# A change to a kernel

A Trainium2 kernel in raw Bass. Each change is traced through the code before it is run; then its result is given, and at the end why.

## The inputs

From the reference program:

~~~python
kernel_name = 'mk_adj_resnorm_d4_adj_r2_b6daa0'
~~~

The reference program's inputs, by name, type and shape:

~~~text
x: float32 [32, 256, 384]
adj: bool [32, 256, 256]
L0_gnn_W: float32 [12, 384, 32]
L0_gnn_b: float32 [32]
L0_gnn_w_src: float32 [12, 32, 1]
L0_gnn_w_dst: float32 [12, 32, 1]
L0_gnn_H_w: float32 [384, 384]
L0_gnn_H_b: float32 [384]
L1_gnn_Wq: float32 [384, 384]
L1_gnn_bq: float32 [384]
L1_gnn_Wk: float32 [384, 384]
L1_gnn_bk: float32 [384]
L1_gnn_Wv: float32 [384, 384]
L1_gnn_bv: float32 [384]
L1_gnn_Wf: float32 [384, 384]
L1_gnn_bf: float32 [384]
L2_gnn_Wq: float32 [384, 384]
L2_gnn_bq: float32 [384]
L2_gnn_Wk: float32 [384, 384]
L2_gnn_bk: float32 [384]
L2_gnn_Wv: float32 [384, 384]
L2_gnn_bv: float32 [384]
L2_gnn_Wf: float32 [384, 384]
L2_gnn_bf: float32 [384]
L3_gnn_Wq: float32 [384, 384]
L3_gnn_bq: float32 [384]
L3_gnn_Wk: float32 [384, 384]
L3_gnn_bk: float32 [384]
L3_gnn_Wv: float32 [384, 384]
L3_gnn_bv: float32 [384]
L3_gnn_Wf: float32 [384, 384]
L3_gnn_bf: float32 [384]
~~~

## The kernel

This version passes the check below. Parts that the changes do not touch are left out, as marked.

~~~python
import concourse.bass as bass
from concourse import mybir
from contextlib import ExitStack
F32 = mybir.dt.float32
F32R = mybir.dt.float32r
BF16 = mybir.dt.bfloat16
U8 = mybir.dt.uint8
ALU = mybir.AluOpType
ACT = mybir.ActivationFunctionType
P = 128
B, N, D = 32, 256, 384
NT = N // P
DC = D // P
# ... lines 14 to 17 left out
GAT_HEADS, GAT_DIM = 12, 32
HEADS, HEAD_DIM = 6, 64
LAYERS = 3
# ... lines 21 to 24 left out
def at(per_unit, half, u, n):
    return half * (2 * per_unit) + (u * per_unit + n + START)
# ... lines 27 to 29 left out
def f32(ap):
    return ap.bitcast(F32)
def every_slot(eng, first, slot):
    last = first + (HALVES - 1)
# ... lines 34 to 43 left out
    slot(None, (0, 0), None, (0, 0, 0), opening=True)
    slot((0, 0), (0, 1), None, (0, 0, 0), opening=True)
    for layer in range(LAYERS):
# ... lines 47 to 54 left out
        last, then = first + HALVES - 1, first + HALVES
# ... lines 56 to 66 left out
def product(pe, out, a, b, first=True, last=True):
    pe.matmul(out, a[1], b[0], start=first, stop=False)
    pe.matmul(out, a[0], b[1], start=False, stop=False)
    return pe.matmul(out, a[0], b[0], start=False, stop=last)
def gat_phase(nc, x, adj, y, w, w_sd, b_row, hb_rows, ident_dram, sel_dram, att_w, att_w_stage, att_w_loaded):
# ... lines 72 to 75 left out
    PT_BUFS = 2 * QUAD
    with ExitStack() as ctx:
        def sb(name, shape, dt=F32):
            return ctx.enter_context(nc.sbuf_tensor("g_" + name, shape, dt))
        def sem(name):
            return ctx.enter_context(nc.semaphore("g_" + name))
        x_sb = [sb(f"x{p}", [P, NT, D]) for p in range(2)]
# ... lines 83 to 91 left out
        ident = sb("ident", [P, P])
# ... lines 93 to 97 left out
        xt_hi, xt_lo = sb("xt_hi", [P, DC, N], F32R), sb("xt_lo", [P, DC, N], F32R)
# ... lines 99 to 103 left out
        v_sb = sb("v", [P, 3, NT, N])
# ... lines 105 to 108 left out
        pt_sb = sb("pt_copy", [P, PT_BUFS, NT, N])
# ... lines 110 to 112 left out
        residual = [sb(f"residual{p}", [P, NT, D]) for p in range(2)]
        mix = sb("mix", [P, NT, D])
# ... lines 115 to 121 left out
        cx_ps = ctx.enter_context(nc.psum_tensor("g_cx_ps", [P, 512], F32))
        pj_ps = [ctx.enter_context(nc.psum_tensor(f"g_pj{i}", [P, 512], F32)) for i in range(3)]
# ... lines 124 to 132 left out
        pj_hi = sem("pj_hi")
        hi_copied = sem("hi_copied")
        pj_read = sem("pj_read")
        back_made, back_read = sem("back_made"), sem("back_read")
# ... lines 137 to 146 left out
        X, H, TT, SD, G, LAST = 0, 2, 4, 6, 7, 8
# ... lines 148 to 160 left out
        def pt_slot(u, h):
            return (GAT_HEADS * u + h) % PT_BUFS
# ... lines 163 to 168 left out
        def _(sp):
            def load(half, u):
                s = half * 2 + u
                sp.dma_start(x_sb[u][:, :, :], x[bass.ds(s, 1), :, :].rearrange("o (t p) d -> p (o t) d", p=P)).then_inc(x_loaded[u], 16)
# ... lines 173 to 200 left out
        def _(pool):
            start(pool, z_right_done, mask_ready, x_share, x_used, ctx_bias, summed, rstd_done, var_eps, ln_done)
            pool.memset(half_neg[:, :], -0.5).then_inc(half_ready, 1)
            def make_mask(half, u, prev):
# ... lines 205 to 207 left out
                pool.tensor_scalar(mask[u][:, :, :], adj_sb[u][:, :, :], -1.0, -MASKED_GAT, ALU.add, ALU.mult).then_inc(mask_ready, 1)
# ... lines 209 to 217 left out
            def inverse_std(half, u, eps):
                held(pool, aggr, at(NT, half, u, NT), passed)
                pool.tensor_scalar(var[:, :], mv[:, :, 1], eps, None, ALU.add).then_inc(var_eps, 1)
                pool.wait_ge(var_eps, at(1, half, u, 1))
                pool.tensor_tensor(rstd[:, :], var[:, :], half_neg[:, :], ALU.pow).then_inc(rstd_done, 1)
            def add_bias(half, u):
                for t in range(NT):
                    pool.wait_ge(back_read, at(NT, half, u, t + 1))
                    last = pool.tensor_tensor(cx[:, t, :], cx[:, t, :], b_sb[:, :], ALU.add)
                last.then_inc(ctx_bias, 1)
            def total(half, u):
                held(pool, gated, at(1, half, u, 1), passed)
                pool.tensor_tensor(mix[:, :, :], mix[:, :, :], residual[u][:, :, :], ALU.add).then_inc(summed, 1)
            def share_of_x(half, u):
                pool.wait_ge(summed, at(1, half, u, -1))
                held(pool, gate_done, at(NT, half, u, NT), passed)
                pool.tensor_scalar(residual[u][:, :, :], gate[u][:, :, :], -1.0, 3.0, ALU.mult, ALU.add).then_inc(x_share, 1)
                pool.wait_ge(x_share, at(1, half, u, 1))
                pool.tensor_tensor(residual[u][:, :, :], residual[u][:, :, :], x_sb[u][:, :, :], ALU.mult).then_inc(x_used, 1)
            def layer_norm(half, u):
                pool.wait_ge(stored[u], half * 16 + START)
                held(pool, rstd_done, at(1, half, u, 1), passed)
                for t in range(NT):
                    pool.tensor_scalar(out_sb[u][:, t, :], mix[:, t, :], mv[:, t, 0:1], rstd[:, t:t + 1], ALU.subtract, ALU.mult).then_inc(ln_done, 1)
# ... lines 242 to 259 left out
        def _(act):
            start(act, pj_hi, lrelu, exped, pt_even_read, ctx_read, ctx_exp, gate_done)
            act.wait_ge(consts_loaded, 6 * 16)
            for m in range(2):
                act.activation(w_hi[:, m], w_stage[:, m], ACT.Identity).then_inc(w_hi_done, 1)
            act.activation(sd_hi[:, :, :], sd_stage[:, :, :], ACT.Identity).then_inc(w_hi_done, 1)
            act.activation(hb_hi[:, :], hb_stage[:, :], ACT.Identity).then_inc(w_hi_done, 1)
            act.wait_ge(w_hi_done, 4)
            act.activation(hb[0:32, :], hb_hi[0:32, :], ACT.Identity)
            act.activation(hb[64:P, :], hb_hi[64:P, :], ACT.Identity)
            act.activation(ones[:, :], hb_stage[:, 0:P], ACT.Identity, scale=0.0, bias=1.0).then_inc(hb_ready, 1)
            def relu(half, u, h):
                act.wait_ge(scores, at(GAT_HEADS, half, u, h + 1))
                act.wait_ge(exped, at(GAT_HEADS, half, u, h - 2))
                act.activation(v_sb[:, h % 3], z_ps[h % 2][:, :, :], ACT.Relu, scale=-0.8).then_inc(lrelu, 1)
            def exp(half, u, h):
                act.wait_ge(maxed, at(GAT_HEADS, half, u, h + 1))
                act.wait_ge(transposed, at(GAT_HEADS // 2, half, u, h // 2 - 1))
                for t in range(NT):
                    last = act.activation(exps[:, h % 4, t, :], v_sb[:, h % 3, t, :], ACT.Exp, scale=-1.0,
                                          bias=nmax[:, u, h, t:t + 1], accum_out=sums[:, u, h, t:t + 1])
                last.then_inc(exped, 1)
            def even_pt(half, u, pair):
                act.wait_ge(transposed, at(GAT_HEADS // 2, half, u, pair + 1))
                act.wait_ge(contexts, at(GROUPS, half, u, pair // 2 - 1))
                act.activation(pt_sb[:, pt_slot(u, 2 * pair)], pt_ps[0][:, :, :], ACT.Identity).then_inc(pt_even_read, 1)
            def state(half, u, t, prev):
                ps = pj_bank(H + t)
                act.wait_ge(pj_made, step(half, u, H + t) + 1)
                act.activation(th[:, t, :], ps[:, 0:D], ACT.Tanh)
                if prev:
                    act.wait_ge(contexts, at(GROUPS, *prev, GROUPS))
                act.activation(h_sb[u][:, t, :], ps[:, 0:D], ACT.Identity).then_inc(pj_hi, 1)
            def high_sd(half, u):
                ps = pj_bank(SD)
                act.wait_ge(pj_made, step(half, u, SD) + 1)
                act.activation(z_left[u][SRC, :], ps[SRC, 0:N], ACT.Identity)
                act.activation(s_dst[u][DST, :], ps[DST, 0:N], ACT.Identity).then_inc(pj_hi, 1)
            def copy_ct(half, u, g):
                act.wait_ge(contexts, at(GROUPS, half, u, g + 1))
                act.wait_ge(back_made, at(NT, half, u, -NT))
                act.activation(ct[u][:, g, :], cx_ps[:, 0:N], ACT.Identity).then_inc(ctx_read, 1)
# ... lines 302 to 310 left out
            def slot(cur, nxt, prev):
# ... lines 312 to 315 left out
                if prev:
                    even_pt(*prev, 5)
                if cur:
                    exp(*cur, 0)
                    relu(*cur, 2)
                    relu(*cur, 3)
                    exp(*cur, 1)
                if nxt:
                    state(*nxt, 0, prev)
                if cur:
                    exp(*cur, 2)
                    even_pt(*cur, 0)
# ... lines 328 to 331 left out
                if cur:
                    exp(*cur, 3)
                if nxt:
                    state(*nxt, 1, prev)
                if cur:
                    relu(*cur, 6)
                    exp(*cur, 4)
                    even_pt(*cur, 1)
                    relu(*cur, 7)
                    exp(*cur, 5)
                if cur:
                    exp(*cur, 6)
                    relu(*cur, 8)
                    exp(*cur, 7)
                    relu(*cur, 9)
                    even_pt(*cur, 2)
# ... lines 348 to 353 left out
                if cur:
                    exp(*cur, 8)
                    even_pt(*cur, 3)
                    relu(*cur, 10)
                    relu(*cur, 11)
                    exp(*cur, 9)
                if cur:
                    exp(*cur, 10)
                    exp(*cur, 11)
                    even_pt(*cur, 4)
# ... lines 364 to 369 left out
        def _(dve):
            start(dve, pj_read, hi_copied, back_read, maxed, inverted, pt_odd_read, ctx_min, elu_done, gated, bn, aggr)
            dve.wait_ge(consts_loaded, 6 * 16)
            dve.tensor_copy(ident_r[:, :], ident[:, :])
            for p in range(2):
                for part, rows in ((z_left, DST), (s_dst, SRC)):
                    last = dve.tensor_scalar(part[p][rows, :], ident[rows, 0:1].to_broadcast([HALF, N]), 0.0, 1.0, ALU.mult, ALU.add)
            last.then_inc(consts_ready, 1)
            for m in range(2):
                dve.wait_ge(w_hi_done, m + 1)
                dve.tensor_tensor(w_lo[:, m], w_stage[:, m], f32(w_hi[:, m]), ALU.subtract).then_inc(w_split, 1)
            dve.wait_ge(w_hi_done, 3)
            dve.tensor_tensor(sd_lo[:, :, :], sd_stage[:, :, :], f32(sd_hi[:, :, :]), ALU.subtract).then_inc(w_split, 1)
            dve.wait_ge(w_hi_done, 4)
            dve.tensor_tensor(hb[32:64, :], hb_stage[32:64, :], f32(hb_hi[32:64, :]), ALU.subtract).then_inc(w_split, 1)
            def lo_of_step(half, u, k):
                ps = pj_bank(k)
                if k in COPY_STEPS:
                    hi, lo, first = (xt_hi, xt_lo, X) if k < H else (tt_hi, tt_lo, TT)
                    cols = slice((k - first) * P, (k - first + 1) * P)
                    src = ps[:, 0:D].rearrange("p (c n) -> p c n", c=DC)
                    dve.wait_ge(pj_made, step(half, u, k) + 1)
                    dve.tensor_copy(hi[:, :, cols], src).then_inc(hi_copied, 1)
                    dve.wait_ge(hi_copied, at(len(COPY_STEPS), half, u, COPY_STEPS[k]))
                    dve.tensor_tensor(lo[:, :, cols], src, f32(hi[:, :, cols]), ALU.subtract).then_inc(pj_read, 1)
                    return
                dve.wait_ge(pj_hi, at(len(HI_STEPS), half, u, HI_STEPS[SD]))
                for part, q in ((z_left, 3), (s_dst, 1)):
                    rows = slice(32 * q, 32 * q + 32)
                    last = dve.tensor_tensor(part[u][rows, :], ps[rows, 0:N], f32(part[u][rows, :]), ALU.subtract)
                last.then_inc(pj_read, 1)
# ... lines 401 to 403 left out
            def divide(half, u, t):
                dve.wait_ge(inverted, at(1, half, u, 1))
                dve.wait_ge(back_made, at(NT, half, u, t + 1))
                dve.tensor_tensor(cx[:, t, :].rearrange("p (h e) -> p h e", e=GAT_DIM),
                                  back_bank(t)[:, 0:D].rearrange("p (h e) -> p h e", e=GAT_DIM),
                                  recs[:, u, :, t].unsqueeze(2).to_broadcast([P, GAT_HEADS, GAT_DIM]), ALU.mult).then_inc(back_read, 1)
# ... lines 410 to 412 left out
            def elu_and_gate(half, u):
                dve.wait_ge(ctx_exp, at(1, half, u, 1))
                dve.scalar_tensor_tensor(cx[:, :, :], ce[:, :, :], -1.0, cx[:, :, :], ALU.add, ALU.max).then_inc(elu_done, 1)
                dve.wait_ge(elu_done, at(1, half, u, 1))
                dve.wait_ge(ln_done, at(NT, half, u, 0))
                dve.scalar_tensor_tensor(mix[:, :, :], gate[u][:, :, :], 1.0, cx[:, :, :], ALU.add, ALU.mult).then_inc(gated, 1)
            def statistics(half, u):
                dve.wait_ge(summed, at(1, half, u, 1))
                for t in range(NT):
                    dve.bn_stats(stats[:, t, :], mix[:, t, :]).then_inc(bn, 1)
# ... lines 423 to 425 left out
            def maximum(half, u, h):
                held(dve, lrelu, at(GAT_HEADS, half, u, h + 1), passed)
                for t in range(NT):
                    last = dve.tensor_tensor_reduce(
                        out=v_sb[:, h % 3, t, :], in0=z_ps[h % 2][:, t, :], in1=v_sb[:, h % 3, t, :], scale=-1.0,
                        scalar=BIG, op0=ALU.add, op1=ALU.min, accum_out=nmax[:, u, h, t:t + 1])
                last.then_inc(maxed, 1)
            def odd_pt(half, u, pair):
                dve.wait_ge(transposed, at(GAT_HEADS // 2, half, u, pair + 1))
                dve.wait_ge(contexts, at(GROUPS, half, u, pair // 2 - 1))
                dve.tensor_copy(pt_sb[:, pt_slot(u, 2 * pair + 1)], pt_ps[1][:, :, :]).then_inc(pt_odd_read, 1)
            def slot(cur, nxt, prev):
                if nxt:
                    lo_of_step(*nxt, X)
# ... lines 440 to 442 left out
                if nxt:
                    lo_of_step(*nxt, X + 1)
                if prev:
                    odd_pt(*prev, 5)
                    invert(*prev)
                if cur:
                    maximum(*cur, 2)
                    maximum(*cur, 3)
                    odd_pt(*cur, 0)
# ... lines 452 to 456 left out
                if cur:
                    maximum(*cur, 6)
                    odd_pt(*cur, 1)
# ... lines 460 to 471 left out
                if cur:
                    odd_pt(*cur, 2)
# ... lines 474 to 476 left out
                if cur:
                    odd_pt(*cur, 3)
# ... lines 479 to 485 left out
                if cur:
                    odd_pt(*cur, 4)
            every_slot(dve, 0, slot)
        @block.tensor
        def _(pe):
            start(pe, pj_made, back_made, scores, transposed, contexts)
            def transpose_x(half, u, t):
                if t == 0:
                    pe.wait_ge(pj_read, reads(half, u, SD) - len(READ_STEPS))
                    pe.wait_ge(x_loaded[u], half * 32 + 32)
                else:
                    pe.wait_ge(gate_done, at(NT, half, u, -1))
                for c in range(DC):
                    last = pe.transpose(pj_bank(X + t)[:, c * P:(c + 1) * P], x_sb[u][:, t, c * P:(c + 1) * P], ident[:, :])
                last.then_inc(pj_made, 1)
            def make_state(half, u, t):
                pe.wait_ge(pj_read, reads(half, u, X + t))
                rows = slice(t * P, (t + 1) * P)
                for c in range(DC):
                    last = product(pe, pj_bank(H + t)[:, 0:D], (xt_hi[:, c, rows], xt_lo[:, c, rows]), (w_hi[:, 0, c, :], w_lo[:, 0, c, :]),
                                   first=c == 0, last=c == DC - 1)
                last.then_inc(pj_made, 1)
            def transpose_state(half, u, t):
                pe.wait_ge(pj_hi, at(len(HI_STEPS), half, u, HI_STEPS[H + 1]))
                if t == 1:
                    pe.wait_ge(gate_done, at(NT, half, u, 0))
                    pe.wait_ge(back_read, at(NT, half, u, 1 - 2 * NT))
                for c in range(DC):
                    last = pe.transpose(pj_bank(TT + t)[:, c * P:(c + 1) * P], th[:, t, c * P:(c + 1) * P], ident[:, :])
                last.then_inc(pj_made, 1)
            def make_sd(half, u):
                pe.wait_ge(pj_read, reads(half, u, TT + 1))
                pe.wait_ge(back_read, at(NT, half, u, -NT))
                for c in range(DC):
                    last = product(pe, pj_bank(SD)[:, 0:N], (sd_hi[:, c, :], sd_lo[:, c, :]), (tt_hi[:, c, :], tt_lo[:, c, :]),
                                   first=c == 0, last=c == DC - 1)
                last.then_inc(pj_made, 1)
            def make_gate(half, u, t, chunks):
                if 0 in chunks:
                    pe.wait_ge(pj_read, reads(half, u, TT + t))
                out = pj_bank(LAST if t else G)[:, 0:D]
                rows = slice(t * P, (t + 1) * P)
                for c in chunks:
                    product(pe, out, (xt_hi[:, c, rows], xt_lo[:, c, rows]), (w_hi[:, 1, c, :], w_lo[:, 1, c, :]), first=c == 0, last=False)
                if DC - 1 in chunks:
                    pe.matmul(out, ones[:, :], hb[:, :], start=False, stop=True).then_inc(pj_made, 1)
            def make_back(half, u, t, cur, nxt):
                if t == 0:
                    pe.wait_ge(ctx_read, at(GROUPS, half, u, GROUPS))
                    pe.wait_ge(gate_done, at(NT, *(cur or (half, u)), NT))
                if nxt and t == 1:
                    pe.wait_ge(pj_hi, at(len(HI_STEPS), *nxt, HI_STEPS[H]))
                if not nxt:
                    pe.wait_ge(back_read, at(NT, half, u, 0))
                for g in range(GROUPS):
                    last = pe.transpose(back_bank(t)[:, g * P:(g + 1) * P], ct[u][:, g, t * P:(t + 1) * P], ident[:, :])
                last.then_inc(back_made, 1)
# ... lines 543 to 552 left out
            def pair_of_transposes(half, u, pair):
                for i in range(2):
# ... lines 555 to 557 left out
                    for t in range(NT):
                        for kt in range(NT):
                            last = pe.transpose(pt_ps[i][:, kt, t * P:(t + 1) * P], exps[:, h % 4, t, kt * P:(kt + 1) * P], ident[:, :])
                last.then_inc(transposed, 1)
            def four_contexts(half, u, g):
# ... lines 563 to 566 left out
                for kt in range(NT):
                    for i in range(QUAD):
                        h = first + i
                        cols = slice(h * GAT_DIM, (h + 1) * GAT_DIM)
                        last = pe.matmul(cx_ps[i * GAT_DIM:(i + 1) * GAT_DIM, 0:N], h_sb[u][:, kt, cols], pt_sb[:, pt_slot(u, h), kt, :],
                                         start=kt == 0, stop=kt == NT - 1)
                last.then_inc(contexts, 1)
            def slot(cur, nxt, prev):
# ... lines 575 to 600 left out
                if prev:
                    make_back(*prev, 0, cur, nxt)
# ... lines 603 to 606 left out
                if prev:
                    make_back(*prev, 1, cur, nxt)
# ... lines 609 to 637 left out
def attention_phase(nc, y, adj, w, b_col, b_row, ident_dram, w_stage, w_loaded):
    STEPS = 7
    Q, K, V, O = range(4)
    PT_BUFS = 4
    with ExitStack() as ctx:
        def sb(name, shape, dt=F32):
            return ctx.enter_context(nc.sbuf_tensor("a_" + name, shape, dt))
        def sem(name):
            return ctx.enter_context(nc.semaphore("a_" + name))
        x_sb = [sb(f"x{p}", [P, NT, D]) for p in range(2)]
# ... lines 648 to 651 left out
        bc, br = sb("bc", [P, LAYERS, 3, DC]), sb("br", [P, LAYERS, D])
        ident = sb("ident", [P, P])
        half_neg = sb("half_neg", [P, NT])
        xt_hi, xt_lo = sb("xt_hi", [P, DC, N], F32R), sb("xt_lo", [P, DC, N], F32R)
# ... lines 656 to 658 left out
        v_sb = [sb(f"v{p}", [P, NT, D]) for p in range(2)]
# ... lines 660 to 664 left out
        pt_sb = sb("pt_copy", [P, PT_BUFS, NT, N])
        ct_hi = [sb(f"ct_hi{p}", [P, DC, N], F32R) for p in range(2)]
        ct_lo = [sb(f"ct_lo{p}", [P, DC, N], F32R) for p in range(2)]
        residual = [sb(f"residual{p}", [P, NT, D]) for p in range(2)]
        mix = sb("mix", [P, NT, D])
        stats = sb("stats", [P, NT, 6])
        mv = sb("mv", [P, NT, 2])
        var = sb("var", [P, NT])
        rstd = sb("rstd", [P, NT])
# ... lines 674 to 681 stand in the diff
        ident_loaded, bias_loaded = sem("ident_loaded"), sem("bias_loaded")
        half_ready = sem("half_ready")
        w_hi_done, w_split = sem("w_hi_done"), sem("w_split")
        mask_ready, x_biased = sem("mask_ready"), sem("x_biased")
        k_lo_zeroed, owned, moved = sem("k_lo_zeroed"), sem("owned"), [sem(f"moved{c}") for c in range(DC)]
        pj_made = sem("pj_made")
        pj_hi = sem("pj_hi")
        pj_read = sem("pj_read")
        v_read = sem("v_read")
        back_made, back_read = sem("back_made"), sem("back_read")
# ... lines 692 to 697 left out
        ct_hi_done, ct_split = sem("ct_hi_done"), sem("ct_split")
        bn, aggr, var_eps, rstd_done, ln_done = sem("bn"), sem("aggr"), sem("var_eps"), sem("rstd_done"), sem("ln_done")
        X, QK, VS = (0, 1), (2, 4, 6), (3, 5)
        HI_STEPS = len(X) + len(QK)
        BANK_ORDER = ("x0", "x1", "qk0", "v0", "qk1", "v1", "qk2", "back0", "back1")
        def step(half, u, k):
# ... lines 704 to 711 stand in the diff
            return (HEADS * u + h) % PT_BUFS
        K_HI, Q_LO, Q_HI = range(3)
        STACK_K, STACK_Q = range(2)
        def split_slot(u, c):
            return split[(u + c) % 2]
        def moves_of(half, u, samples_back=0):
# ... lines 718 to 720 left out
        def rows_of(s):
            return slice(s * HEAD_DIM, (s + 1) * HEAD_DIM)
        def samples(half, u):
            return y[bass.ds(half * 2 + u, 1), :, :].rearrange("o (t p) d -> p (o t) d", p=P)
        block = ctx.enter_context(nc.Block())
        @block.sync
        def _(sp):
            def load(pair, u):
                sp.dma_start(x_sb[u][:, :, :], samples(pair, u)).then_inc(x_loaded[u], 16)
# ... lines 730 to 739 left out
            def move(half, u, c):
                held(sp, pj_read, split_of(half, u, QK[c]), passed)
                held(sp, scores, scored(half, u, c), passed)
                for s in range(2):
                    sp.dma_start(f32(stack[rows_of(1 - s), c, s, :, :]), f32(split_slot(u, c)[rows_of(s), K_HI:Q_LO + 1, :])).then_inc(moved[c], 16)
# ... lines 745 to 764 left out
            sp.dma_start(ident[:, :], ident_dram).then_inc(ident_loaded, 16)
            load(0, 0)
            for layer in range(LAYERS):
                sp.dma_start(bc[:, layer, :, :], b_col[layer:layer + 1, :, :].rearrange("o p n -> p (o n)").rearrange("p (m c) -> p m c", m=3)).then_inc(bias_loaded, 16)
# ... lines 769 to 782 left out
        def _(pool):
# ... lines 784 to 787 left out
            def make_mask(half, u, prev):
# ... lines 789 to 791 left out
                pool.tensor_scalar(mask[u][:, :, :], adj_sb[u][:, :, :], -1.0, -NEG * HEAD_DIM ** 0.5, ALU.add, ALU.mult).then_inc(mask_ready, 1)
            def add_output_bias(half, u, layer):
                pool.wait_ge(pj_made, step(half, u, X[1]))
                pool.wait_ge(back_read, at(NT, half, u, -NT))
                for t in range(NT):
                    last = pool.tensor_tensor(residual[u][:, t, :], x_sb[u][:, t, :], br[:, layer, :], ALU.add)
                last.then_inc(x_biased, 1)
            def inverse_std(half, u, eps):
                held(pool, aggr, at(NT, half, u, NT), passed)
                pool.tensor_scalar(var[:, :], mv[:, :, 1], eps, None, ALU.add).then_inc(var_eps, 1)
                pool.wait_ge(var_eps, at(1, half, u, 1))
                pool.tensor_tensor(rstd[:, :], var[:, :], half_neg[:, :], ALU.pow).then_inc(rstd_done, 1)
            def layer_norm(half, u):
                pool.wait_ge(stored[u], half * 16 + START)
                held(pool, rstd_done, at(1, half, u, 1), passed)
                for t in range(NT):
                    pool.tensor_scalar(out_sb[u][:, t, :], mix[:, t, :], mv[:, t, 0:1], rstd[:, t:t + 1], ALU.subtract, ALU.mult).then_inc(ln_done, 1)
            def split_weights(layer, part):
# ... lines 810 to 812 left out
                for m in (2 * part, 2 * part + 1):
                    pool.tensor_copy(w_hi[layer % 2][:, m], w_stage[:, m]).then_inc(w_hi_done, 1)
                    held(pool, w_hi_done, 4 * layer + m + 1, passed)
                    pool.tensor_tensor(w_lo[layer % 2][:, m], w_stage[:, m], f32(w_hi[layer % 2][:, m]), ALU.subtract).then_inc(w_split, 1)
            def slot(cur, nxt, prev, layers, opening=False, part=None):
                if nxt:
                    make_mask(*nxt, prev)
                if part is not None and layers[1] + 1 < LAYERS:
                    split_weights(layers[1] + 1, part)
# ... lines 822 to 826 left out
            pool.wait_ge(bias_loaded, LAYERS * 32)
            every_slot_of_all_layers(pool, slot)
        @block.scalar
        def _(act):
            start(act, pj_hi, owned, v_read, exped, pt_even_read, ct_hi_done)
# ... lines 832 to 846 stand in the diff
                act.wait_ge(scores, scored(half, u, c))
                for s in range(2):
                    last = act.activation(stack[rows_of(s), c, s, :, :], f32(split_slot(u, c)[rows_of(s), K_HI:Q_HI + 1:2, :]), ACT.Identity)
                last.then_inc(owned, 1)
            def exp(half, u, h):
                act.wait_ge(maxed, at(HEADS, half, u, h + 1))
                act.wait_ge(transposed, at(HEADS, half, u, h - 3))
                for t in range(NT):
                    last = act.activation(probs[:, (HEADS * u + h) % 4, t, :], logits[:, h % 2, t, :], ACT.Exp, scale=-1.0,
                                          bias=nmax[:, u, h, t:t + 1], accum_out=sums[:, u, h, t:t + 1])
                last.then_inc(exped, 1)
            def even_pt(half, u, c):
                act.wait_ge(transposed, at(HEADS, half, u, 2 * c + 1))
                act.wait_ge(contexts, at(DC, half, u, c - 1))
                act.activation(pt_sb[:, pt_slot(u, 2 * c)], pt_ps[0][:, :, :], ACT.Identity).then_inc(pt_even_read, 1)
# ... lines 862 to 909 stand in the diff
            act.wait_ge(bias_loaded, LAYERS * 32)
            every_slot_of_all_layers(act, slot)
        @block.vector
        def _(dve):
            start(dve, pj_read, back_read, maxed, inverted, normed, pt_odd_read, ct_split, bn, aggr)
# ... lines 915 to 925 stand in the diff
                    last = dve.scalar_tensor_tensor(k_lo[rows, c, s, :], ps[rows, K * N:(K + 1) * N], bc[rows, layer, K, c:c + 1],
                                                    f32(parts[rows, K_HI, :]), ALU.add, ALU.subtract)
                last.then_inc(pj_read, 1)
            def mask_and_max(half, u, h):
                if h == 0:
                    dve.wait_ge(mask_ready, at(1, half, u, 1))
                dve.wait_ge(scores, at(HEADS, half, u, h + 1))
                held(dve, exped, at(HEADS, half, u, h - 1), passed)
                for t in range(NT):
                    last = dve.tensor_tensor_reduce(
                        out=logits[:, h % 2, t, :], in0=s_ps[h % 2][:, t, :], in1=mask[u][:, t, :], scale=-HEAD_DIM ** -0.5,
                        scalar=BIG, op0=ALU.add, op1=ALU.min, accum_out=nmax[:, u, h, t:t + 1])
                last.then_inc(maxed, 1)
            def odd_pt(half, u, c):
                dve.wait_ge(transposed, at(HEADS, half, u, 2 * c + 2))
                dve.wait_ge(contexts, at(DC, half, u, c - 1))
# ... lines 942 to 948 stand in the diff
                dve.reciprocal(recs[:, u, h, :], sums[:, u, h, :]).then_inc(inverted, 1)
                dve.wait_ge(inverted, at(HEADS, half, u, h + 1))
                for t in range(NT):
                    last = dve.tensor_scalar(probs[:, (HEADS * u + h) % 4, t, :], probs[:, (HEADS * u + h) % 4, t, :], recs[:, u, h, t:t + 1], None, ALU.mult)
                last.then_inc(normed, 1)
            def add_back(half, u, t):
# ... lines 955 to 961 stand in the diff
                    dve.bn_stats(stats[:, t, :], mix[:, t, :]).then_inc(bn, 1)
                for t in range(NT):
                    held(dve, bn, at(NT, half, u, t + 1), passed)
# ... lines 965 to 1011 stand in the diff
                dve.tensor_tensor(w_lo[0][:, m], w_stage[:, m], f32(w_hi[0][:, m]), ALU.subtract).then_inc(w_split, 1)
            dve.wait_ge(bias_loaded, LAYERS * 32)
            dve.wait_ge(k_lo_zeroed, 1)
            every_slot_of_all_layers(dve, slot)
# ... lines 1016 to 1063 stand in the diff
                pe.wait_ge(maxed, at(HEADS, half, u, 2 * c))
                pe.wait_ge(pj_read, split_of(half, u, QK[c]))
                pe.wait_ge(owned, at(DC, half, u, c + 1))
                pe.wait_ge(moved[c], moves_of(half, u))
                for s in range(2):
                    for t in range(NT):
                        queries = stack[:, c, s, STACK_Q, t * P:(t + 1) * P]
                        pe.matmul(s_ps[s][:, t, :], queries, k_lo[:, c, s, :], start=True, stop=False)
                        last = pe.matmul(s_ps[s][:, t, :], queries, stack[:, c, s, STACK_K, :], start=False, stop=True)
                    last.then_inc(scores, 1)
            def pair_of_transposes(half, u, c):
                for h in (2 * c, 2 * c + 1):
                    i = (HEADS * u + h) % 4
                    pe.wait_ge(normed, at(HEADS, half, u, h + 1))
                    pe.wait_ge(pt_read[h % 2], evictions(half, u, h - 2))
                    for t in range(NT):
                        for kt in range(NT):
                            last = pe.transpose(pt_ps[h % 2][:, kt, t * P:(t + 1) * P], probs[:, i, t, kt * P:(kt + 1) * P], ident[:, :])
                    last.then_inc(transposed, 1)
            def pair_of_contexts(half, u, c):
# ... lines 1084 to 1129 stand in the diff
def load_att_weights(sp, w, layer, w_stage, w_loaded):
    sp.dma_start(w_stage[:, :, :, :], w[bass.ds(layer, 1), :, :].rearrange("o p n -> p (o n)").rearrange("p (m c n) -> p m c n", m=4, c=DC)).then_inc(w_loaded, 16)
def build(nc, x, adj, gat_w, gat_sd, gat_b, gat_hb, att_w, att_b_col, att_b_row, ident, sel, y):
    with ExitStack() as ctx:
        w_stage = ctx.enter_context(nc.sbuf_tensor("w_stage", [P, 4, DC, D], F32))
        w_loaded = ctx.enter_context(nc.semaphore("w_loaded"))
        gat_phase(nc, x, adj, y, gat_w, gat_sd, gat_b, gat_hb, ident, sel, att_w, w_stage, w_loaded)
        attention_phase(nc, y, adj, att_w, att_b_col, att_b_row, ident, w_stage, w_loaded)
def kernel(**inputs):
# ... lines 1139 to 1146 left out
    for h in range(GAT_HEADS):
        rows = slice(h * GAT_DIM, (h + 1) * GAT_DIM)
        for q, name in enumerate(("L0_gnn_w_dst", "L0_gnn_w_dst", "L0_gnn_w_src", "L0_gnn_w_src")):
            w_sd[rows, 32 * q + h] = a[name][h, :, 0]
# ... lines 1151 to 1155 left out
    arrays = {
# ... lines 1157 to 1165 left out
        "ident": np.eye(P, dtype=np.float32),
# ... lines 1167 to 1174 left out
~~~

## The check

Each version is built for the chip and then run in the instruction-level simulator with its race detector on. The run must end, and the outputs must be finite and agree with the reference within bounds. A version can fail by a data race, a semaphore race, a deadlock, NaN or inf, wrong values, a read of memory that it has not written, or a refusal by the build. The simulator fills memory that was never written with NaN and refuses most reads of bytes that still belong to an earlier tile.

## Change 1, to the kernel above

~~~diff
--- before.py
+++ after.py
@@ -674,8 +674,8 @@
         out_sb = [sb(f"out{p}", [P, NT, D]) for p in range(2)]
         s_ps = [ctx.enter_context(nc.psum_tensor(f"a_s{i}", [P, NT, N], F32)) for i in range(2)]
         pt_ps = [ctx.enter_context(nc.psum_tensor(f"a_pt{i}", [P, NT, N], F32)) for i in range(2)]
-        cx_ps = [ctx.enter_context(nc.psum_tensor(f"a_cx{i}", [P, 512], F32)) for i in range(2)]
-        pj_ps = [ctx.enter_context(nc.psum_tensor(f"a_pj{i}", [P, 512], F32)) for i in range(2)]
+        cx_ps = ctx.enter_context(nc.psum_tensor("a_cx", [P, 512], F32))
+        pj_ps = [ctx.enter_context(nc.psum_tensor(f"a_pj{i}", [P, 512], F32)) for i in range(3)]
         passed = sem("passed")
         x_loaded = [sem(f"x_loaded{p}") for p in range(2)]
         stored = [sem(f"stored{p}") for p in range(2)]
@@ -704,8 +704,8 @@
             return at(STEPS, half, u, k + 1)
         def split_of(half, u, k):
             return at(HI_STEPS, half, u, (X + QK).index(k) + 1)
-        def bank(u, what):
-            return pj_ps[(u + BANK_ORDER.index(what)) % 2]
+        def bank(what):
+            return pj_ps[BANK_ORDER.index(what) % 3]
         def evictions(half, u, h):
             return at(HEADS // 2, half, u, h // 2 + 1)
         def pt_slot(u, h):
@@ -832,15 +832,15 @@
             def copy_v(half, u, t):
                 act.wait_ge(pj_made, step(half, u, VS[t]))
                 act.wait_ge(contexts, at(DC, half, u, -DC))
-                act.activation(v_sb[u][:, t, :], bank(u, f"v{t}")[:, 0:D], ACT.Identity).then_inc(v_read, 1)
+                act.activation(v_sb[u][:, t, :], bank(f"v{t}")[:, 0:D], ACT.Identity).then_inc(v_read, 1)
             def high_xt(half, u, t):
                 act.wait_ge(pj_made, step(half, u, X[t]))
-                act.activation(xt_hi[:, :, t * P:(t + 1) * P], bank(u, f"x{t}")[:, 0:D].rearrange("p (c n) -> p c n", c=DC), ACT.Identity).then_inc(pj_hi, 1)
+                act.activation(xt_hi[:, :, t * P:(t + 1) * P], bank(f"x{t}")[:, 0:D].rearrange("p (c n) -> p c n", c=DC), ACT.Identity).then_inc(pj_hi, 1)
             def high_qk(half, u, c, layer):
                 act.wait_ge(pj_made, step(half, u, QK[c]))
                 act.wait_ge(moved[(c + 1) % DC], moves_of(half, u, 0 if c == DC - 1 else 1))
                 for m, part in ((Q, Q_HI), (K, K_HI)):
-                    last = act.activation(split_slot(u, c)[:, part, :], bank(u, f"qk{c}")[:, m * N:(m + 1) * N], ACT.Identity, bias=bc[:, layer, m, c:c + 1])
+                    last = act.activation(split_slot(u, c)[:, part, :], bank(f"qk{c}")[:, m * N:(m + 1) * N], ACT.Identity, bias=bc[:, layer, m, c:c + 1])
                 last.then_inc(pj_hi, 1)
             def own_rows(half, u, c):
                 act.wait_ge(pj_hi, split_of(half, u, QK[c]))
@@ -862,48 +862,47 @@
             def high_ct(half, u, c, layer):
                 act.wait_ge(contexts, at(DC, half, u, c + 1))
                 act.wait_ge(back_made, at(NT, half, u, -NT))
-                act.activation(ct_hi[u][:, c, :], cx_ps[(DC * u + c) % 2][:, 0:N], ACT.Identity, bias=bc[:, layer, V, c:c + 1]).then_inc(ct_hi_done, 1)
+                act.activation(ct_hi[u][:, c, :], cx_ps[:, 0:N], ACT.Identity, bias=bc[:, layer, V, c:c + 1]).then_inc(ct_hi_done, 1)
             def slot(cur, nxt, prev, layers, opening=False, part=None):
                 cur_layer, nxt_layer, prev_layer = layers
                 if prev:
-                    even_pt(*prev, 1)
-                if cur:
-                    own_rows(*cur, 1)
-                if prev:
                     high_ct(*prev, 0, prev_layer)
                 if nxt:
                     high_xt(*nxt, 0)
                     high_xt(*nxt, 1)
                 if cur:
-                    own_rows(*cur, 2)
+                    own_rows(*cur, 1)
                 if prev:
                     even_pt(*prev, 2)
                     high_ct(*prev, 1, prev_layer)
+                if cur:
+                    exp(*cur, 0)
                 if nxt:
                     high_qk(*nxt, 0, nxt_layer)
                 if cur:
-                    exp(*cur, 0)
                     exp(*cur, 1)
+                    own_rows(*cur, 2)
+                    exp(*cur, 2)
+                if nxt:
+                    high_qk(*nxt, 1, nxt_layer)
+                if cur:
+                    exp(*cur, 3)
+                if nxt:
+                    copy_v(*nxt, 0)
+                if prev:
+                    high_ct(*prev, 2, prev_layer)
                 if nxt:
                     own_rows(*nxt, 0)
                 if cur:
-                    exp(*cur, 2)
-                if nxt:
-                    high_qk(*nxt, 1, nxt_layer)
-                    copy_v(*nxt, 0)
-                if cur:
-                    exp(*cur, 3)
                     even_pt(*cur, 0)
+                if cur:
+                    exp(*cur, 4)
                 if nxt:
                     copy_v(*nxt, 1)
-                if prev:
-                    high_ct(*prev, 2, prev_layer)
-                if cur:
-                    exp(*cur, 4)
-                if nxt:
                     high_qk(*nxt, 2, nxt_layer)
                 if cur:
                     exp(*cur, 5)
+                    even_pt(*cur, 1)
             act.wait_ge(w_loaded, 16)
             for m in range(4):
                 act.activation(w_hi[0][:, m], w_stage[:, m], ACT.Identity).then_inc(w_hi_done, 1)
@@ -915,11 +914,11 @@
             def low_xt(half, u, t):
                 dve.wait_ge(pj_hi, split_of(half, u, X[t]))
                 cols = slice(t * P, (t + 1) * P)
-                dve.tensor_tensor(xt_lo[:, :, cols], bank(u, f"x{t}")[:, 0:D].rearrange("p (c n) -> p c n", c=DC), f32(xt_hi[:, :, cols]), ALU.subtract).then_inc(pj_read, 1)
+                dve.tensor_tensor(xt_lo[:, :, cols], bank(f"x{t}")[:, 0:D].rearrange("p (c n) -> p c n", c=DC), f32(xt_hi[:, :, cols]), ALU.subtract).then_inc(pj_read, 1)
             def low_qk(half, u, c, layer):
                 dve.wait_ge(pj_hi, split_of(half, u, QK[c]))
                 dve.wait_ge(scores, scored(half, u, c))
-                parts, ps = split_slot(u, c), bank(u, f"qk{c}")
+                parts, ps = split_slot(u, c), bank(f"qk{c}")
                 dve.scalar_tensor_tensor(parts[:, Q_LO, :], ps[:, Q * N:(Q + 1) * N], bc[:, layer, Q, c:c + 1], f32(parts[:, Q_HI, :]), ALU.add, ALU.subtract)
                 for s in range(2):
                     rows = rows_of(s)
@@ -942,7 +941,7 @@
                 dve.tensor_copy(pt_sb[:, pt_slot(u, 2 * c + 1)], pt_ps[1][:, :, :]).then_inc(pt_odd_read, 1)
             def low_ct(half, u, c, layer):
                 dve.wait_ge(ct_hi_done, at(DC, half, u, c + 1))
-                dve.scalar_tensor_tensor(ct_lo[u][:, c, :], cx_ps[(DC * u + c) % 2][:, 0:N], bc[:, layer, V, c:c + 1], f32(ct_hi[u][:, c, :]),
+                dve.scalar_tensor_tensor(ct_lo[u][:, c, :], cx_ps[:, 0:N], bc[:, layer, V, c:c + 1], f32(ct_hi[u][:, c, :]),
                                          ALU.add, ALU.subtract).then_inc(ct_split, 1)
             def normalise(half, u, h):
                 dve.wait_ge(exped, at(HEADS, half, u, h + 1))
@@ -955,7 +954,7 @@
                 dve.wait_ge(x_biased, at(1, half, u, 1))
                 dve.wait_ge(ln_done, at(NT, half, u, 0))
                 dve.wait_ge(back_made, at(NT, half, u, t + 1))
-                dve.tensor_tensor(mix[:, t, :], bank(u, f"back{t}")[:, 0:D], residual[u][:, t, :], ALU.add).then_inc(back_read, 1)
+                dve.tensor_tensor(mix[:, t, :], bank(f"back{t}")[:, 0:D], residual[u][:, t, :], ALU.add).then_inc(back_read, 1)
             def statistics(half, u):
                 for t in range(NT):
                     dve.wait_ge(back_read, at(NT, half, u, t + 1))
@@ -965,47 +964,46 @@
                     dve.bn_aggr(mv[:, t, :], stats[:, t, :]).then_inc(aggr, 1)
             def slot(cur, nxt, prev, layers, opening=False, part=None):
                 cur_layer, nxt_layer, prev_layer = layers
+                if prev:
+                    low_ct(*prev, 0, prev_layer)
+                    normalise(*prev, 5)
                 if nxt:
                     low_xt(*nxt, 0)
                     low_xt(*nxt, 1)
-                if prev:
-                    low_ct(*prev, 0, prev_layer)
-                    odd_pt(*prev, 2)
                 if cur:
                     mask_and_max(*cur, 0)
                     mask_and_max(*cur, 1)
+                if prev:
+                    low_ct(*prev, 1, prev_layer)
+                    odd_pt(*prev, 2)
+                if cur:
+                    mask_and_max(*cur, 2)
+                    normalise(*cur, 0)
+                    mask_and_max(*cur, 3)
                 if nxt:
                     low_qk(*nxt, 0, nxt_layer)
                 if cur:
-                    normalise(*cur, 0)
-                    mask_and_max(*cur, 2)
                     normalise(*cur, 1)
-                    mask_and_max(*cur, 3)
+                if nxt:
+                    low_qk(*nxt, 1, nxt_layer)
+                if cur:
+                    mask_and_max(*cur, 4)
                     normalise(*cur, 2)
                 if prev:
-                    low_ct(*prev, 1, prev_layer)
-                if nxt:
-                    low_qk(*nxt, 1, nxt_layer)
+                    low_ct(*prev, 2, prev_layer)
                 if cur:
                     normalise(*cur, 3)
-                    mask_and_max(*cur, 4)
                     odd_pt(*cur, 0)
-                if prev:
-                    low_ct(*prev, 2, prev_layer)
-                if cur:
                     mask_and_max(*cur, 5)
                     normalise(*cur, 4)
                 if nxt:
                     low_qk(*nxt, 2, nxt_layer)
-                if cur:
-                    normalise(*cur, 5)
                 if prev:
                     add_back(*prev, 0)
-                if cur:
-                    odd_pt(*cur, 1)
-                if prev:
                     add_back(*prev, 1)
                     statistics(*prev)
+                if cur:
+                    odd_pt(*cur, 1)
             dve.wait_ge(w_loaded, 16)
             for m in range(4):
                 dve.wait_ge(w_hi_done, m + 1)
@@ -1016,48 +1014,52 @@
         @block.tensor
         def _(pe):
             def transpose_x(half, u, t, opening):
-                if opening:
-                    pe.wait_ge(v_read, at(NT, half, u, 0))
+                if t == 0:
                     pe.wait_ge(pj_read, at(HI_STEPS, half, u, 0))
-                pe.wait_ge(back_read, at(NT, half, u, t + 1 - 3 * NT))
-                if t == 0:
                     pe.wait_ge(x_loaded[u], half * 32 + 32)
+                else:
+                    pe.wait_ge(back_read, at(NT, half, u, 1 - 3 * NT))
                 for c in range(DC):
-                    last = pe.transpose(bank(u, f"x{t}")[:, c * P:(c + 1) * P], x_sb[u][:, t, c * P:(c + 1) * P], ident[:, :])
+                    last = pe.transpose(bank(f"x{t}")[:, c * P:(c + 1) * P], x_sb[u][:, t, c * P:(c + 1) * P], ident[:, :])
                 last.then_inc(pj_made, 1)
-            def make_qk(half, u, chunk, layer):
+            def make_qk(half, u, chunk, layer, opening):
                 if chunk == 0:
                     pe.wait_ge(w_split, 4 * layer + 4)
-                pe.wait_ge(pj_read, split_of(half, u, X[1] if chunk == 0 else QK[chunk - 1]))
+                    if opening:
+                        pe.wait_ge(v_read, at(NT, half, u, 0))
+                    pe.wait_ge(back_read, at(NT, half, u, -2 * NT))
+                    pe.wait_ge(pj_read, split_of(half, u, X[1]))
+                elif chunk == 2:
+                    pe.wait_ge(v_read, at(NT, half, u, 1))
                 hi, lo = w_hi[layer % 2], w_lo[layer % 2]
                 cols = slice(chunk * P, (chunk + 1) * P)
                 for m in (Q, K):
                     for c in range(DC):
-                        last = product(pe, bank(u, f"qk{chunk}")[:, m * N:(m + 1) * N], (hi[:, m, c, cols], lo[:, m, c, cols]), (xt_hi[:, c, :], xt_lo[:, c, :]),
+                        last = product(pe, bank(f"qk{chunk}")[:, m * N:(m + 1) * N], (hi[:, m, c, cols], lo[:, m, c, cols]), (xt_hi[:, c, :], xt_lo[:, c, :]),
                                        first=c == 0, last=c == DC - 1)
                 last.then_inc(pj_made, 1)
             def make_v(half, u, t, layer):
                 if t == 1:
-                    pe.wait_ge(v_read, at(NT, half, u, 1))
+                    pe.wait_ge(pj_read, split_of(half, u, QK[0]))
                 hi, lo = w_hi[layer % 2], w_lo[layer % 2]
                 rows = slice(t * P, (t + 1) * P)
                 for c in range(DC):
-                    last = product(pe, bank(u, f"v{t}")[:, 0:D], (xt_hi[:, c, rows], xt_lo[:, c, rows]), (hi[:, V, c, :], lo[:, V, c, :]),
+                    last = product(pe, bank(f"v{t}")[:, 0:D], (xt_hi[:, c, rows], xt_lo[:, c, rows]), (hi[:, V, c, :], lo[:, V, c, :]),
                                    first=c == 0, last=c == DC - 1)
                 last.then_inc(pj_made, 1)
             def make_back(half, u, t, nxt, layer):
                 if t == 0:
                     pe.wait_ge(ct_split, at(DC, half, u, DC))
                 if nxt and t == 0:
+                    pe.wait_ge(pj_read, split_of(*nxt, QK[1]))
+                elif nxt:
                     pe.wait_ge(v_read, at(NT, *nxt, NT))
-                elif nxt:
-                    pe.wait_ge(pj_read, split_of(*nxt, QK[2]))
                 elif t == 0:
                     pe.wait_ge(back_read, at(NT, half, u, 0))
                 hi, lo = w_hi[layer % 2], w_lo[layer % 2]
                 rows = slice(t * P, (t + 1) * P)
                 for c in range(DC):
-                    last = product(pe, bank(u, f"back{t}")[:, 0:D], (ct_hi[u][:, c, rows], ct_lo[u][:, c, rows]), (hi[:, O, c, :], lo[:, O, c, :]),
+                    last = product(pe, bank(f"back{t}")[:, 0:D], (ct_hi[u][:, c, rows], ct_lo[u][:, c, rows]), (hi[:, O, c, :], lo[:, O, c, :]),
                                    first=c == 0, last=c == DC - 1)
                 last.then_inc(back_made, 1)
             def pair_of_scores(half, u, c):
@@ -1084,46 +1086,47 @@
                 pe.wait_ge(pt_even_read, evictions(half, u, 2 * c))
                 pe.wait_ge(pt_odd_read, evictions(half, u, 2 * c + 1))
                 pe.wait_ge(v_read, at(NT, half, u, NT))
-                pe.wait_ge(ct_split, at(DC, half, u, c - 1))
+                pe.wait_ge(ct_split, at(DC, half, u, c))
                 for kt in range(NT):
                     for s in range(2):
                         h = 2 * c + s
-                        last = pe.matmul(cx_ps[(DC * u + c) % 2][rows_of(s), 0:N], v_sb[u][:, kt, h * HEAD_DIM:(h + 1) * HEAD_DIM], pt_sb[:, pt_slot(u, h), kt, :],
+                        last = pe.matmul(cx_ps[rows_of(s), 0:N], v_sb[u][:, kt, h * HEAD_DIM:(h + 1) * HEAD_DIM], pt_sb[:, pt_slot(u, h), kt, :],
                                          start=kt == 0, stop=kt == NT - 1)
                 last.then_inc(contexts, 1)
             def slot(cur, nxt, prev, layers, opening=False, part=None):
                 _, nxt_layer, prev_layer = layers
+                if nxt:
+                    transpose_x(*nxt, 0, opening)
                 if prev:
                     pair_of_contexts(*prev, 0)
                 if nxt:
-                    transpose_x(*nxt, 0, opening)
                     transpose_x(*nxt, 1, opening)
+                if cur:
+                    pair_of_scores(*cur, 0)
                 if prev:
                     pair_of_contexts(*prev, 1)
                     pair_of_transposes(*prev, 2)
                 if nxt:
-                    make_qk(*nxt, 0, nxt_layer)
+                    make_qk(*nxt, 0, nxt_layer, opening)
+                if cur:
+                    pair_of_scores(*cur, 1)
+                if nxt:
                     make_v(*nxt, 0, nxt_layer)
-                if cur:
-                    pair_of_scores(*cur, 1)
-                if nxt:
-                    make_qk(*nxt, 1, nxt_layer)
+                    make_qk(*nxt, 1, nxt_layer, opening)
+                if cur:
+                    pair_of_scores(*cur, 2)
                 if prev:
                     pair_of_contexts(*prev, 2)
                 if cur:
                     pair_of_transposes(*cur, 0)
-                    pair_of_scores(*cur, 2)
                 if nxt:
                     make_v(*nxt, 1, nxt_layer)
-                    make_qk(*nxt, 2, nxt_layer)
+                    make_qk(*nxt, 2, nxt_layer, opening)
+                if prev:
+                    make_back(*prev, 0, nxt, prev_layer)
+                    make_back(*prev, 1, nxt, prev_layer)
                 if cur:
                     pair_of_transposes(*cur, 1)
-                if prev:
-                    make_back(*prev, 0, nxt, prev_layer)
-                if nxt:
-                    pair_of_scores(*nxt, 0)
-                if prev:
-                    make_back(*prev, 1, nxt, prev_layer)
             start(pe, pj_made, back_made, scores, transposed, contexts)
             pe.wait_ge(ident_loaded, 16)
             every_slot_of_all_layers(pe, slot)
~~~

### Trace

1. Hunks in order.
- Allocation: `cx_ps` shrinks from two tiles to one; `pj_ps` grows from two to three.
- `bank(what)` becomes `BANK_ORDER.index(what) % 3`, without `u`.
- ACT `copy_v`, `high_xt`, `high_qk` and `high_ct` take the new names.
- ACT `slot` is reordered: `own_rows`, `even_pt(1)`, `high_ct(2)`, `copy_v`.
- DVE `low_xt`, `low_qk`, `low_ct` and `add_back` take the new names.
- DVE `slot` is reordered; `normalise(5)` moves to the next slot.
- PE `transpose_x`, `make_qk`, `make_v`, `make_back` get new waits on `pj_read`, `back_read`, `v_read`.
- `pair_of_contexts` waits `ct_split` at `c` instead of `c - 1`.
- PE `slot` is reordered; `pair_of_scores(0)` moves into the next slot.

2. PSUM space: s 2, pt 2, cx 1, pj 3 tiles, each 2 KiB per partition, are 8 banks, exactly the PSUM page's count in the Trainium skill. It fits. No printed use indexes `cx_ps` as a list, and no printed `bank(u, ...)` call survives.

3. Bank map: bank 0 holds x0, v0, qk2; bank 1 holds x1, qk1, back0; bank 2 holds qk0, v1, back1. PE makes x0, x1, qk0, v0, qk1, v1, qk2, back0, back1, which agrees with `QK = (2, 4, 6)` and `VS = (3, 5)`. Let nxt = s, cur = s-1, prev = s-2.

4. Is each steady refill guarded?
- x0 follows qk2(s-1): `pj_read, at(HI_STEPS, half, u, 0)`, and DVE's read itself waits on ACT's `pj_hi`.
- x1 follows back0(s-3): `1 - 3 * NT` gives 2s-5 = 2(s-3)+1. Exact.
- qk0 follows back1(s-3): `-2 * NT` gives 2s-4. Exact.
- v0 follows x0 and qk1 follows x1: the `split_of(half, u, X[1])` wait in `make_qk` 0 covers both.
- v1 follows qk0: `split_of(half, u, QK[0])`.
- qk2 follows v0: `v_read, at(NT, half, u, 1)`.
- back0 follows qk1: `split_of(*nxt, QK[1])`.
- back1 follows v1: `v_read, at(NT, *nxt, NT)`.

5. Edges. In sample (0,1)'s slot there was no earlier back, so bank 2 still holds v1 of (0,0); `opening` adds `v_read` at 0. Bank 1 holds qk1 of (0,0), closed by `pj_read` at 0. Sample (1,0) comes after a slot with no prev, so bank 2 holds v1 of (0,1). If its slot is not opening, `back_read` at 4-4 is already met. Is that a race? `transpose_x` 0 waits for `low_qk(2)` of (0,1), which waits for `high_qk(2)`, issued on ACT after `copy_v(1)`. The PSUM page calls ScalarE's queue strict FIFO, and this code already marks several activations by an increment on the last, as in `exp`. The chain orders it. Without nxt, both backs follow backs of the preceding sample, and `back_read, at(NT, half, u, 0)` covers both.

6. Single `cx_ps`: contexts c waits for c splits of this sample; c=0 needs all three of the preceding one. `low_ct` itself waits on `ct_hi_done`, so both readers are finished. The two matmul halves start at partitions 0 and 64, in different quadrants, so their `start` flags do not clear each other.

7. `split` slots: qk(s,0) reuses the slot of qk(s-1,1). `own_rows(cur,1)` precedes `high_qk(nxt,0)`, which waits `moved[1]` for one sample back. `own_rows(cur,2)` now follows `high_qk(nxt,0)`; does that overwrite its input? Slots (u+0)%2 and (1-u+2)%2 differ, and it precedes `high_qk(nxt,1)`, which shares its slot. `own_rows(nxt,0)` precedes `high_qk(nxt,2)`. The moves wait for `pj_read`, so DVE's reads are covered too.

8. Other buffers. `probs`: exp(cur,0) needs prev heads 0..2 transposed; exp(cur,2) and (cur,3) need heads 4 and 5, given by `pair_of_transposes(*prev, 2)` early in the slot. `pt_sb`: `even_pt(cur,0)` reuses slots of prev pair 1 and waits for contexts through pair 1. `logits`: `held(dve, exped, h - 1)` stands. `v_sb[u]`: `-DC` demands all contexts of s-2. `xt_hi`: overwritten only after x0(s) is made, behind all qk and v matmuls of s-1 on PE, whose matmuls complete in order.

9. Count order per semaphore. `pj_hi` and `pj_read` run x0, x1, qk0, qk1, qk2. `owned` runs cur 1, cur 2, nxt 0. `normed` runs prev 5, then cur 0..4. `transposed`, `contexts` and `scores` stay sequential. `pt_odd_read` runs prev 2, cur 0, cur 1. No count crosses another.

10. Deadlock, first part of a middle slot. PE contexts(prev,0) lets ACT `high_ct(0)` run, then DVE `low_ct(0)` and `normalise(prev,5)`. Its `exped` comes from the end of the former ACT slot. PE x1 uses `back_read` and scores(cur,0) uses `owned`, both of the former slot. Contexts(prev,1) needs one split, done. Transposes(prev,2) need `normed` 6, done. ACT then passes `even_pt(2)`, `high_ct(1)`, `exp(0)`; DVE has max 0 and 1. Scores(cur,1) need `maxed` 2 and `owned` 2, both available.

11. Second part. Scores(cur,2) need max 3 and `own_rows(cur,2)`. Max 3 needs exp 1, and ACT reaches both before `exp(2)`. Contexts(prev,2) need `low_ct(1)` and the pair 2 evictions, earlier on their queues. That releases `copy_v(0)`. Transposes(cur,0) need normalise 1, behind `low_qk(0)`, which needs `high_qk(0)` and scores(cur,0). v1 and qk2 follow. `high_qk(2)` wants `moved[0]` of nxt, which rests on `low_qk(0)` and scores(cur,0). back0 wants `low_ct(2)` and `low_qk(1)`; back1 wants `copy_v(1)`. Transposes(cur,1) want normalise 2 and 3. Last come `even_pt(1)` on ACT and `odd_pt(1)` on DVE. No cycle appears.

12. SP's slot order, the Pool waits around `split_weights` and the definition of `scored` are left out, so their part stays unjudged. On PE the printed side does not ask SP for `moved[0]` earlier than before: scores(nxt,0), which needed `moved[0]` inside the slot, has moved later.

13. Forecast: every refill of the three pj banks has a matching wait, and the printed queues advance. The riskiest access is qk0 into bank 2 at sample (1,0), over v1 of (0,1). It is closed by `pe.wait_ge(pj_read, at(HI_STEPS, half, u, 0))` with ACT's issue order. The version is expected to pass.

Verdict before the run: it passes the check (chance of passing: 88 in 100).

### Result

The version failed with a data race.

~~~text
RaceCondition: Single-core race (core 0)
WRITE(a_split0) without proper synchronization with prior op READ(a_split0) which is Activation instruction #1747, but this WRITE is only synchronized with Activation instructions through #1746.
Prior Instruction I-11734 : ACT Activation wait:S[a_scores]>=4 out=[dt.float32r@a_stack_set:[[3072, 64], [1, 512]]] in=[dt.float32@a_split0_set:[[768, 64], [512, 2], [1, 256]], 0, 1, 0] func=ActivationFunctionType.Identity 
Current Instruction I-11741 : ACT Activation wait:S[a_moved0]>=40 out=[dt.float32r@a_split0_set+512:[[768, 128], [1, 256]]] in=[dt.float32@a_pj0_set:[[512, 128], [1, 256]], dt.float32@a_bc_set+2:[[27, 128], [1, 1]], 1, 0] func=ActivationFunctionType.Identity 
~~~

## Trying a fix

The message names two ACT accesses to `a_split0`: the prior read, #1747, is the first half of `own_rows(*nxt, 0)`; the current write into Q_HI is `high_qk(*nxt, 2)`, reading `pj_ps[0]`. Slots u and u+2 coincide. Queue order alone is not credited. Formerly `make_qk` 2 waited on `pj_read` of QK[1], whose `high_qk` followed `own_rows`. Its new wait, `v_read` at 1, ends at `copy_v` 0, now issued before `own_rows`; `moved[0]` comes from SP and does not count `owned`. The reorder likewise strands `own_rows(*cur, 1)` before `high_qk(*nxt, 0)` and `own_rows(*cur, 2)` before `high_qk(*nxt, 1)`. The repair must count the reader two chunks back: `owned` at c-1. One wait in `high_qk` serves all three and keeps the new orders.

~~~diff
--- before.py
+++ after.py
@@ -839,4 +839,5 @@
             def high_qk(half, u, c, layer):
                 act.wait_ge(pj_made, step(half, u, QK[c]))
+                act.wait_ge(owned, at(DC, half, u, c - 1))
                 act.wait_ge(moved[(c + 1) % DC], moves_of(half, u, 0 if c == DC - 1 else 1))
                 for m, part in ((Q, Q_HI), (K, K_HI)):
~~~

Counts -1, 0 and 1 name the preceding sample's chunks 1 and 2 and this sample's chunk 0, exactly the former users of each slot. Each increment stands earlier in ACT's queue, so the wait cannot close a cycle, and later ones come from ACT after it. `owned` is in ACT's `start` list, so the first sample's lower count should be met. SP's and Pool's left-out waits may still hide a second fault. Chance of passing: 82 in 100.

The patched version passed the check.

The run confirms that the one wait clears the reported race and brings no other failure under the check; the patched version was not run on a chip. It cures the fault by waiting for the slot's last copy to finish. It gives up only the unguarded overlap with that copy and keeps every line of the change. The two other pairs, between neighbouring samples, share the wait, but no run tested them alone.

## Why change 1 failed

The check's rule, as the message shows it: between two ACT instructions, queue order alone does not complete an earlier access. Before the change, `own_rows(*cur, 1)` preceded `high_xt`, and `own_rows(*cur, 2)` preceded `high_qk(*nxt, 0)`; the `pj_hi` of those later activations reached PE through `pj_read`.

In the Trainium skill, the PSUM page gives ScalarE strict FIFO; the ScalarE page, about 93 ns of overlap. Whole activations separate the reported pair, so harm on a chip is improbable.

The trace in hindsight. Step 7 had the very pair and closed it wrongly: "`own_rows(nxt,0)` precedes `high_qk(nxt,2)`." That is issue order on ACT, accepted as completion. The same shortcut closed chunks 0 and 1 there, though no message reports those pairs.

The code itself shows the stricter rule: `own_rows` waits for `pj_hi`, and ACT waits `w_hi_done, 4` on its own increments. Step 4 checked that the new `v_read` wait guards bank 0, but never asked what the deleted `QK[chunk - 1]` wait had also ordered. The swap alone did not strand the pair: in the old ACT order `copy_v` 0 also followed `own_rows(*nxt, 0)`. In the new order `high_qk(*nxt, 1)` precedes that read as well, so the old wait would not have covered it either. The move of `own_rows(*nxt, 0)` in ACT's queue decides. Step 13 named qk0 the riskiest access because step 7 had closed this one.

Step 5 is different: there a later ACT increment, on `high_qk` 2, covers the earlier `copy_v(1)` and reaches PE through `pj_read`. Its conclusion stands, and the patched version leaves those lines as they were.

To carry over. When a change swaps one cross-engine wait for another, or moves an instruction in its queue, list every same-engine buffer reuse that the old waits and order protected indirectly. For each reuse, find a wait ahead of it, direct or through other engines, whose increment comes from the earlier access or, where that access is compute, from a later compute instruction on that engine's queue; where that access is compute, an explicit drain between the two serves too. Successive TensorE writes into PSUM from one row tile need none, as the accumulating matmuls of `product` show.
